# A change to a kernel

A Trainium2 kernel in Tile for eight cores. Each change is traced through the code before it is run; then its result is given, and at the end why.

## The inputs

From the reference program:

~~~python
kernel_name = 'mk_prb_d1_jaxref_r8_9fe5c6'
~~~

The reference program's inputs, by name, type and shape, before any split over the cores:

~~~text
L0_attn_x: bfloat16 [32, 256, 128]
L0_attn_Wq: bfloat16 [128, 128]
L0_attn_bq: bfloat16 [128]
L0_attn_Wk: bfloat16 [128, 128]
L0_attn_bk: bfloat16 [128]
L0_attn_Wv: bfloat16 [128, 128]
L0_attn_bv: bfloat16 [128]
L0_attn_Wo: bfloat16 [128, 128]
L0_attn_bo: bfloat16 [128]
L0_attn_Wt: bfloat16 [128, 1]
L0_attn_bt: bfloat16 [1]
L0_attn_Wg: bfloat16 [128, 128]
L0_attn_bg: bfloat16 [128]
L0_ffn_weight: bfloat16 [128, 128]
~~~

## The kernel

This version passes the check below.

~~~python
import math
import numpy as np
import ml_dtypes
from concourse import mybir
import concourse.bass as bass
A = mybir.ActivationFunctionType
O = mybir.AluOpType
X = mybir.AxisListType.X
F32 = mybir.dt.float32
F16 = mybir.dt.float16
BF = mybir.dt.bfloat16
I32 = mybir.dt.int32
I16 = mybir.dt.int16
PSUM = bass.MemoryType.PSUM
NB = 4
H = 16
T = 60.0
GZ = 1.0 / (256 * 0.318)
Z0 = 0.74
D0 = 0.12
D1 = 0.03
OFF3 = 30720 * D0 / 1024
OFF5 = 31232 * D1 / 512
LN2 = math.log(2.0)
BIG = 8.0
B16 = math.log(1.0 - 2.0 ** -12)
def input_shard_spec():
    return {"L0_attn_x": (("core_a", "core_b", "hbm"), None, None)}
def _constants():
    p = np.arange(128)
    eye = np.eye(128, dtype=np.float32)
    head = p // 8
    bm = (head[:, None] == head[None, :]) / 256.0
    m16 = (head[:, None] == np.arange(16)[None, :]) / 256.0
    sel = np.where((p[:, None] % 16) == np.arange(16)[None, :], -0.5, 0.0)
    av16 = np.full((128, 128), 1 / 512.0)
    c16 = np.concatenate([eye, bm, m16, sel, av16], 1).astype(np.float16)
    col = np.zeros((4, 32), np.float32)
    blk = np.zeros((4, 32), np.float32)
    for j in range(4):
        col[j, j] = 1.0
        blk[j, 8 * j:8 * j + 8] = 1.0
    rep = lambda a: np.broadcast_to(a.reshape(1, -1), (128, 128))
    cbf = np.concatenate([
        eye, -(BIG / 2) * eye, rep(col) * 2.0 ** -105, rep(col) * 2.0 ** -109, rep(col) * 0.5, rep(blk),
    ], 1).astype(ml_dtypes.bfloat16)
    c32 = np.concatenate([
        eye, np.broadcast_to(np.arange(9.0)[None, :], (128, 9)), ((p[:, None] // 8) % 8 == np.arange(8)[None, :]),
    ], 1).astype(np.float32)
    return c16, cbf, c32
def kernel(tc, ins, outs):
    nc = tc.nc
    g = lambda n: ins["L0_attn_" + n]
    c16_d, cbf_d, c32_d = (nc.inline_tensor(np.ascontiguousarray(a), name=n) for a, n in zip(_constants(), ("c16_d", "cbf_d", "c32_d")))
    nc.scalar.preload_act_table_set("natural_log_exp_and_others")
    from contextlib import ExitStack
    with ExitStack() as es:
        cp = es.enter_context(tc.tile_pool(name="cp", bufs=1))
        pb = es.enter_context(tc.tile_pool(name="pb", bufs=4))
        wk = es.enter_context(tc.tile_pool(name="wk", bufs=4))
        gr = es.enter_context(tc.tile_pool(name="gr", bufs=6))
        sc = es.enter_context(tc.tile_pool(name="sc", bufs=5, space=PSUM))
        ms = es.enter_context(tc.tile_pool(name="ms", bufs=3, space=PSUM))
        xs = cp.tile([128, NB, 2, 128], BF, name="xs")
        nc.sync.dma_start(out=xs[:, 0], in_=g("x")[0].rearrange("(p t) d -> p t d", t=2))
        c16 = cp.tile([128, 416], F16, name="c16")
        nc.sync.dma_start(out=c16[:], in_=c16_d[:, :])
        Vps = [cp.tile([128, 2, 16, 32], BF, name="Vp%d" % i) for i in range(NB)]
        W = cp.tile([128, 512], BF, name="W")
        bias = cp.tile([1, 5, 128], BF, name="bias")
        for i, n in enumerate(("q", "k", "v", "g")):
            nc.scalar.dma_start(out=W[:, 128 * i:128 * i + 128], in_=g("W" + n)[:, :])
        for i, n in enumerate(("q", "k", "v", "g", "o")):
            nc.sync.dma_start(out=bias[:, i], in_=g("b" + n)[None, :])
        for b in range(1, NB):
            nc.sync.dma_start(out=xs[:, b], in_=g("x")[b].rearrange("(p t) d -> p t d", t=2))
        cbf = cp.tile([128, 768], BF, name="cbf")
        c32 = cp.tile([128, 145], F32, name="c32")
        nc.sync.dma_start(out=cbf[:], in_=cbf_d[:, :])
        nc.sync.dma_start(out=c32[:], in_=c32_d[:, :])
        Wo = cp.tile([128, 128], BF, name="Wo")
        Wf = cp.tile([128, 128], BF, name="Wf")
        Wt = cp.tile([128, 1], BF, name="Wt")
        bt = cp.tile([128, 1], BF, name="bt")
        nc.gpsimd.dma_start(out=Wo[:], in_=g("Wo")[:, :])
        nc.gpsimd.dma_start(out=Wf[:], in_=ins["L0_ffn_weight"][:, :])
        nc.gpsimd.dma_start(out=Wt[:], in_=g("Wt")[:, :])
        nc.gpsimd.dma_start(out=bt[:], in_=g("bt")[None, :].to_broadcast([128, 1]))
        for v in Vps:
            nc.gpsimd.memset(v[:], 0.0)
        id16, bm, m16, sel = c16[:, 0:128], c16[:, 128:256], c16[:, 256:272], c16[:, 272:288]
        idb, nbig = cbf[:, 0:128], cbf[:, 128:256]
        oh3, oh5, oh1, blk = (cbf[:, 256 + 128 * i:384 + 128 * i].rearrange("p (j c) -> p j c", j=4) for i in range(4))
        id32, io9, hm8, avg = c32[:, 0:128], c32[:, 128:137], c32[:, 137:145], c16[:, 288:416]
        ones = cp.tile([1, 128], BF, name="ones")
        nc.vector.memset(ones[:], 1.0)
        consts = cp.tile([128, 8], F32, name="consts")
        for i, v in enumerate((1e-5, 8 * LN2, 1.0)):
            nc.vector.memset(consts[:, i:i + 1], v)
        c_eps, c_8ln2, c_1 = (consts[:, i:i + 1] for i in range(3))
        sf = cp.tile([128, 128], F16, name="sf")
        nc.scalar.activation(sf[:], Wf[:], A.Sign)
        sfp = sc.tile([128, 128], F16, name="sfp", tag="sc")
        nc.tensor.transpose(sfp[:], sf[:], id16)
        SF = cp.tile([128, 128], F16, name="SF")
        nc.vector.tensor_tensor(SF[:], sfp[:], id16, O.add)
        wtr = cp.tile([128, 128], F32, name="wtr")
        nc.vector.tensor_copy(wtr[:], Wt[:].to_broadcast([128, 128]))
        st = [dict() for _ in range(NB)]
        free = [1] * 3
        def acquire():
            while not free:
                yield
            free.pop()
        def ptile(b, shape, dt, name):
            return sc.tile(shape, dt, name=name, tag="sc")
        def prologue(b):
            s = st[b]
            bs = wk.tile([128, 2, 6], F32, name="bs")
            mv = wk.tile([128, 2, 2], F32, name="mv")
            for t in range(2):
                nc.vector.bn_stats(bs[:, t], xs[:, b, t])
                nc.vector.bn_aggr(mv[:, t], bs[:, t])
            rs = wk.tile([128, 2], F32, name="rs")
            nc.scalar.activation(rs[:], mv[:, :, 1], A.Ln, bias=c_eps)
            nc.scalar.activation(rs[:], rs[:], A.Exp, scale=-0.5)
            yield
            xn = wk.tile([128, 2, 128], F16, name="xn")
            for t in range(2):
                nc.vector.tensor_scalar(xn[:, t], xs[:, b, t], mv[:, t, 0:1], rs[:, t:t + 1], O.subtract, O.mult)
            yield
            xp = ptile(b, [128, 2, 128], F16, name="xp")
            for t in range(2):
                nc.tensor.transpose(xp[:, t], xn[:, t], id16)
            s["xnT"] = xnT = pb.tile([128, 2, 128], F16, name="xnT")
            xsum = wk.tile([128, 1], F32, name="xsum")
            nc.scalar.activation(xnT[:], xp[:], A.Copy, accum_out=xsum[:])
            yield
            n2 = wk.tile([128, 2, 32], F32, name="n2")
            s["eg"] = eg = pb.tile([128, 2, 128], F32, name="eg")
            s["Vp"] = Vp = Vps[b]
            pq = wk.tile([128, 2, 256], F32, name="pq")
            pv = wk.tile([128, 2, 128], BF, name="pv")
            sq = wk.tile([128, 2, 256], F32, name="sq")
            for t in range(2):
                pj = ptile(b, [128, 512], F32, name="pj")
                nc.tensor.matmul(pj[:], lhsT=xnT[:, t], rhs=W[:], start=True, stop=False)
                nc.tensor.matmul(pj[:], lhsT=ones[:], rhs=bias[:, 0:4], start=False, stop=True)
                nc.scalar.copy(pq[:, t], pj[:, 0:256])
                nc.vector.tensor_copy(pv[:, t], pj[:, 256:384])
                nc.scalar.activation(eg[:, t], pj[:, 384:512], A.Exp, scale=-1.0)
                yield
            nc.vector.tensor_tensor(sq[:], pq[:], pq[:], O.mult)
            tp = ptile(b, [128, 1], F32, name="tp")
            nc.tensor.matmul(tp[:], lhsT=wtr[:], rhs=xsum[:], start=True, stop=True)
            tl = wk.tile([128, 1], F32, name="tl")
            nc.vector.scalar_tensor_tensor(tl[:], tp[:], -1 / 256.0, bt[:], O.mult, O.subtract)
            for j in range(4):
                vi = pv[:].rearrange("p t (i j d) -> p j t i d", i=4, j=4)[:, j]
                vo = Vp[:].rearrange("p t (i j) c -> p j t i c", j=4)[:, j, :, :, 8 * j:8 * j + 8]
                for t in range(2):
                    nc.gpsimd.tensor_copy(vo[:, t], vi[:, t])
            yield
            nc.vector.tensor_reduce(n2[:], sq[:].rearrange("p t (h d) -> p t h d", d=8), X, O.add)
            rn = wk.tile([128, 2, 32], F32, name="rn")
            nc.vector.tensor_scalar(rn[:], n2[:], 1e-24, None, O.max)
            yield
            nc.scalar.activation(rn[:], rn[:], A.Ln, scale=65536.0)
            nc.scalar.activation(rn[:], rn[:], A.Exp, scale=-0.5, bias=c_8ln2)
            nc.scalar.activation(tl[:], tl[:], A.Exp)
            yield
            qr = wk.tile([128, 2, 128], F16, name="qr")
            kr = wk.tile([128, 2, 129], F16, name="kr")
            nc.gpsimd.memset(kr[:, :, 128:129], 1.0)
            hd = lambda ap: ap.rearrange("p (h d) -> p h d", d=8)
            for t in range(2):
                rb = rn[:, t].unsqueeze(2).to_broadcast([128, 32, 8])
                nc.vector.tensor_tensor(hd(kr[:, t, 0:128]), hd(pq[:, t, 128:256]), rb[:, 16:32], O.mult)
                nc.vector.tensor_tensor(hd(qr[:, t]), hd(pq[:, t, 0:128]), rb[:, 0:16], O.mult)
            nc.vector.tensor_scalar(tl[:], tl[:], 1.0, None, O.add)
            nc.vector.reciprocal(tl[:], tl[:])
            nc.vector.tensor_scalar(tl[:], tl[:], 0.5, None, O.add)
            s["rt"] = rt = pb.tile([128, 1], F32, name="rt")
            nc.vector.reciprocal(rt[:], tl[:])
            s["ft"] = ft = pb.tile([128, 1], F32, name="ft")
            nc.vector.tensor_scalar(ft[:], tl[:], -B16, -BIG / 2 - 2e-6, O.mult, O.add)
            yield
            kp = ptile(b, [128, 2, 2, 128], F16, name="kp")
            for t in range(2):
                nc.tensor.transpose(kp[:, 0, t], kr[:, t, 0:128], id16)
                nc.tensor.transpose(kp[:, 1, t], qr[:, t], id16)
            kq = pb.tile([128, 2, 256], F16, name="kq")
            nc.vector.tensor_copy(kq[:], kp[:].rearrange("p x t c -> p x (t c)"))
            s["kT"] = kT = kq[:, 0]
            gm = ptile(b, [128, 129], F32, name="gm")
            for t in range(2):
                nc.tensor.matmul(gm[:], lhsT=kr[:, t, 0:128], rhs=kr[:, t], start=t == 0, stop=t == 1)
            gs = wk.tile([128, 144], F16, name="gs")
            nc.vector.tensor_tensor(gs[:, 0:128], gm[:, 0:128], bm, O.mult)
            kb = wk.tile([128, 1], F32, name="kb")
            nc.vector.tensor_copy(kb[:], gm[:, 128:129])
            nc.vector.tensor_scalar(gs[:, 128:144], m16, kb[:], None, O.mult)
            yield
            yield
            s["q8T"] = q8T = pb.tile([128, 8, 256], F16, name="q8T")
            for j in range(8):
                nc.vector.tensor_scalar(q8T[:, j], kq[:, 1], hm8[:, j:j + 1], None, O.mult)
            yp = ptile(b, [128, 2, 144], F32, name="yp")
            for t in range(2):
                nc.tensor.matmul(yp[:, t], lhsT=kq[:, 1, 128 * t:128 * t + 128], rhs=gs[:], start=True, stop=True)
            ty = wk.tile([128, 2, 128], F32, name="ty")
            nc.vector.tensor_tensor(ty[:], yp[:, :, 0:128], qr[:], O.mult)
            e2 = wk.tile([128, 2, 16], F32, name="e2")
            nc.vector.tensor_reduce(e2[:], ty[:].rearrange("p t (h d) -> p t h d", d=8), X, O.add)
            mu = wk.tile([128, 2, 16], F32, name="mu")
            nc.vector.tensor_copy(mu[:], yp[:, :, 128:144])
            m2 = wk.tile([128, 2, 16], F32, name="m2")
            nc.vector.tensor_tensor(m2[:], mu[:], mu[:], O.mult)
            nc.vector.tensor_tensor(e2[:], e2[:], m2[:], O.subtract)
            nc.vector.tensor_scalar(e2[:], e2[:], 1e-8, None, O.max)
            yield
            sd = wk.tile([128, 2, 16], F32, name="sd")
            nc.scalar.activation(sd[:], e2[:], A.Ln)
            nc.scalar.activation(sd[:], sd[:], A.Exp, scale=0.5)
            yield
            s["t"] = t0 = pb.tile([128, 32], F32, name="t0")
            nc.vector.scalar_tensor_tensor(t0[:], sd[:].rearrange("p t h -> p (t h)"), Z0, mu[:].rearrange("p t h -> p (t h)"), O.mult, O.add)
            sdh = wk.tile([128, 2, 16], F16, name="sdh")
            nc.vector.tensor_copy(sdh[:], sd[:])
            ap_ = ptile(b, [128, 8], F32, name="ap_")
            k = 0
            for t in range(2):
                for a in range(2):
                    nc.tensor.matmul(ap_[:], lhsT=avg, rhs=sdh[:, t, 8 * a:8 * a + 8], start=k == 0, stop=k == 3)
                    k += 1
            av = wk.tile([128, 8], F32, name="av")
            nc.vector.tensor_copy(av[:], ap_[:])
            ib = wk.tile([128, 8], F32, name="ib")
            nc.vector.reciprocal(ib[:], av[:])
            s["be3"] = be3 = pb.tile([128, 8], F32, name="be3")
            s["be5"] = be5 = pb.tile([128, 8], F32, name="be5")
            nc.vector.tensor_scalar(be3[:], ib[:], 1024 / D0, None, O.mult)
            nc.gpsimd.tensor_scalar(be5[:], ib[:], 512 / D1, None, O.mult)
            s["avx"] = avx = pb.tile([128, 32], F32, name="avx")
            nc.vector.tensor_copy(avx[:].rearrange("p (g c) -> p g c", c=8), av[:].unsqueeze(1).to_broadcast([128, 4, 8]))
            tv = wk.tile([128, 32], F32, name="tv")
            nc.vector.scalar_tensor_tensor(tv[:], avx[:], -OFF3, t0[:], O.mult, O.add)
            split_t(b, tv)
            nc.gpsimd.tensor_scalar(eg[:], eg[:], 1e18, None, O.min)
            yield
        def gate(b):
            eg = st[b]["eg"]
            nc.scalar.activation(eg[:], eg[:], A.Ln, bias=c_1)
            nc.scalar.activation(eg[:], eg[:], A.Exp, scale=-1.0)
        def split_t(b, t):
            s = st[b]
            s["hl"] = hl = pb.tile([128, 2, 32], F16, name="hl")
            tv = t[:].rearrange("p (t h) -> p t h", t=2)
            nc.vector.tensor_copy(hl[:, :, 0:16], tv)
            nc.vector.tensor_tensor(hl[:, :, 16:32], tv, hl[:, :, 0:16], O.subtract)
        def fold_t(b, tp):
            hl = st[b]["hl"]
            tp = tp.rearrange("p (t c) -> p t c", t=2)
            for t in range(2):
                for i in range(4):
                    nc.tensor.matmul(tp[32 * i:32 * i + 32, t], lhsT=hl[:, t], rhs=id16, start=t == 0, stop=t == 1,
                                     skip_group_check=True, tile_position=(0, 32 * i))
            tT = wk.tile([128, 256], F16, name="tT")
            nc.scalar.copy(tT[:], tp.rearrange("p t c -> p (t c)"))
            return tT
        def scores(b, pr, tT):
            s = st[b]
            S = [sc.tile([128, 512], F32, name="S", tag="sc") for _ in range(2)]
            for a in range(2):
                r = slice(64 * a, 64 * a + 64)
                nc.tensor.matmul(S[a][:], lhsT=sel[r, pr + 8 * a:pr + 8 * a + 1].to_broadcast([64, 128]),
                                 rhs=tT[r, :].unsqueeze(1).to_broadcast([64, 2, 256]), start=True, stop=False)
            for kt in range(2):
                for a in range(2):
                    r = slice(64 * a, 64 * a + 64)
                    nc.tensor.matmul(S[a][:, 256 * kt:256 * kt + 256], lhsT=s["kT"][r, 128 * kt:128 * kt + 128],
                                     rhs=s["q8T"][r, pr], start=False, stop=kt == 1)
            return S
        def count(C, pr, w, oh):
            for kt in range(2):
                for a in range(2):
                    h = pr + 8 * a
                    i, j = h // 4, h % 4
                    nc.tensor.matmul(C[32 * i:32 * i + 32, 0:256], lhsT=oh[:, j], rhs=w[:, a, 256 * kt:256 * kt + 256],
                                     start=(j == 0 and kt == 0), stop=(j == 3 and kt == 1), tile_position=(0, 32 * i))
        def evac(C):
            cs = wk.tile([128, 2, 128], F32, name="cs")
            nc.scalar.copy(cs[:].rearrange("p t c -> p (t c)"), C[:, 0:256])
            return cs
        def to_rows(C, cs):
            ct = C[:, 256:512].rearrange("p (t c) -> p t c", t=2)
            for t in range(2):
                nc.tensor.transpose(ct[:, t], cs[:, t], id32)
            return ct.rearrange("p t (i c) -> p (t i) c", c=32)[:, :, 0:4]
        def multi_count_pass(b, n):
            s = st[b]
            yield from acquire()
            C = ms.tile([128, 512], F32, name="C", tag="ms")
            tT = fold_t(b, C[:, 256:512])
            yield
            be, oh, msk = (s["be3"], oh3, 0x7C00) if n == 3 else (s["be5"], oh5, 0x7E00)
            def front(pr):
                S = scores(b, pr, tT)
                w = gr.tile([128, 2, 512], I16, name="w")
                for a in range(2):
                    nc.scalar.activation(w[:, a], S[a][:], A.Relu, scale=be[:, pr:pr + 1])
                nc.vector.tensor_scalar(w[:], w[:], msk, None, O.bitwise_and)
                return w
            w = front(0)
            yield
            for pr in range(8):
                nw = front(pr + 1) if pr < 7 else None
                count(C, pr, w[:].bitcast(BF), oh)
                w = nw
                yield
            cs = evac(C)
            yield
            cv = to_rows(C, cs)
            yield
            xi = wk.tile([128, 32], I32, name="xi")
            nc.vector.tensor_copy(xi[:].rearrange("p (a b) -> p a b", b=4), cv)
            free.append(1)
            D = wk.tile([128, n, 32], I32, name="D%d" % n)
            bits = 8 if n == 3 else 4
            nc.vector.tensor_scalar(D[:, 0], xi[:], 16, None, O.arith_shift_right)
            for k in range(1, n):
                sh = bits * (n - 1 - k)
                if sh:
                    nc.vector.tensor_scalar(D[:, k], xi[:], sh, 2 ** bits - 1, O.arith_shift_right, O.bitwise_and)
                else:
                    nc.vector.tensor_scalar(D[:, k], xi[:], 2 ** bits - 1, None, O.bitwise_and)
            yield
            ld = wk.tile([128, n - 1, 32], F32, name="ld%d" % n)
            li = wk.tile([128, n - 1, 32], I32, name="li%d" % n)
            nc.vector.tensor_scalar(ld[:], D[:, 1:n], 1.0, None, O.add)
            nc.vector.tensor_scalar(li[:], ld[:].bitcast(I32), -1.0, float(0x7EF311C0), O.mult, O.add)
            ld = li[:].bitcast(F32)
            Cm = wk.tile([128, n, 32], F32, name="Cm%d" % n)
            nc.vector.tensor_copy(Cm[:, 0], D[:, 0])
            for k in range(1, n):
                nc.vector.tensor_tensor(Cm[:, k], Cm[:, k - 1], D[:, k], O.add)
            e = wk.tile([128, 32], F32, name="e")
            nc.vector.tensor_scalar(e[:], Cm[:, 0], T, -2 * T, O.max, O.add)
            nc.vector.scalar_tensor_tensor(e[:], Cm[:, n - 1], T, e[:], O.min, O.add)
            yield
            u = wk.tile([128, n - 1, 32], F32, name="u%d" % n)
            nc.vector.scalar_tensor_tensor(u[:], Cm[:, 1:n], 0.5 - T, ld, O.add, O.mult)
            nc.vector.tensor_scalar(u[:], u[:], 0.0, 1.0, O.max, O.min)
            if n == 5:
                nc.vector.tensor_tensor(u[:, 0:2], u[:, 0:2], u[:, 2:4], O.add)
            nc.vector.tensor_tensor(u[:, 0], u[:, 0], u[:, 1], O.add)
            dd = D0 if n == 3 else D1
            nc.vector.scalar_tensor_tensor(e[:], e[:], GZ / dd, u[:, 0], O.mult, O.add)
            nc.vector.tensor_scalar(e[:], e[:], -(n - 1) / 2.0, dd, O.add, O.mult)
            nc.vector.tensor_tensor(e[:], e[:], s["avx"][:], O.mult)
            tn = pb.tile([128, 32], F32, name="tn%d" % n)
            nc.vector.tensor_tensor(tn[:], s["t"][:], e[:], O.add)
            s["t"] = tn
            if n == 3:
                tv = wk.tile([128, 32], F32, name="tv")
                nc.vector.scalar_tensor_tensor(tv[:], s["avx"][:], -OFF5, tn[:], O.mult, O.add)
                split_t(b, tv)
            else:
                split_t(b, tn)
            yield
        def exact_pass(b):
            s = st[b]
            yield from acquire()
            C = ms.tile([128, 512], F32, name="C", tag="ms")
            tT = fold_t(b, C[:, 256:512])
            yield
            cand = wk.tile([128, 2, 16, 9], F32, name="cand")
            nc.vector.tensor_scalar(cand[:, :, :, 0], s["t"][:].rearrange("p (t h) -> p t h", t=2), BIG / 2, None, O.add)
            def front(pr):
                S = scores(b, pr, tT)
                m = gr.tile([128, 2, 512], BF, name="m")
                for a in range(2):
                    nc.scalar.activation(m[:, a], S[a][:], A.Sign)
                return m
            m = front(0)
            yield
            for pr in range(8):
                nm = front(pr + 1) if pr < 7 else None
                count(C, pr, m, oh1)
                Bt = [sc.tile([128, 2, 256], F32, name="Bt", tag="sc") for _ in range(2)]
                hs = [(a, pr + 8 * a, slice(64 * a, 64 * a + 64)) for a in range(2)]
                for t in range(2):
                    for a, h, r in hs:
                        nc.tensor.matmul(Bt[a][:, t], lhsT=s["q8T"][r, pr, 128 * t:128 * t + 128], rhs=s["kT"][r, :],
                                         start=t == 0, stop=False, skip_group_check=True)
                for a, h, r in hs:
                    for t in range(2):
                        for kt in range(2):
                            nc.tensor.matmul(Bt[a][:, t, 128 * kt:128 * kt + 128],
                                             lhsT=m[:, a, 256 * kt + 128 * t:256 * kt + 128 * t + 128],
                                             rhs=nbig, start=False, stop=(t == 1 and kt == 1), skip_group_check=True)
                for a, h, r in hs:
                    for t in range(2):
                        nc.vector.max(cand[:, t, h, 1:9], Bt[a][:, t])
                m = nm
                yield
            cs = evac(C)
            yield
            cv = to_rows(C, cs)
            yield
            mi = wk.tile([128, 32], F32, name="mi")
            nc.vector.tensor_scalar(mi[:].rearrange("p (a b) -> p a b", b=4), cv, -1.0, -64.0, O.mult, O.add)
            free.append(1)
            nc.vector.tensor_scalar(mi[:], mi[:], 0.0, 8.0, O.max, O.min)
            oh = wk.tile([128, 32, 9], F32, name="oh")
            nc.vector.tensor_tensor(oh[:], io9.unsqueeze(1).to_broadcast([128, 32, 9]), mi[:].unsqueeze(2).to_broadcast([128, 32, 9]), O.is_equal)
            nc.vector.tensor_tensor(oh[:], oh[:], cand[:].rearrange("p t h c -> p (t h) c"), O.mult)
            tf = pb.tile([128, 32], F32, name="tf")
            nc.vector.tensor_reduce(tf[:], oh[:], X, O.add)
            nc.vector.tensor_scalar(tf[:], tf[:], s["ft"][:], None, O.add)
            split_t(b, tf)
            yield
        def final_pass(b):
            s = st[b]
            yield from acquire()
            nd = ms.tile([128, 2, 256], F32, name="nd", tag="ms")
            tT = fold_t(b, nd[:, 1])
            yield
            gate(b)
            def front(pr):
                S = scores(b, pr, tT)
                E = gr.tile([128, 2, 512], F16, name="E")
                for a in range(2):
                    nc.scalar.activation(E[:, a], S[a][:], A.Exp, scale=s["rt"][:])
                P = gr.tile([128, 2, 512], F16, name="P")
                nc.vector.tensor_scalar(P[:], E[:], 1.0, None, O.is_ge)
                nc.vector.tensor_tensor(P[:], P[:], E[:], O.mult)
                return P
            P = front(0)
            yield
            for pr in range(8):
                nP = front(pr + 1) if pr < 7 else None
                for kt in range(2):
                    for w in range(2):
                        for a in range(2):
                            h = pr + 8 * a
                            i, j = h // 4, h % 4
                            nc.tensor.matmul(nd[32 * i:32 * i + 32, w],
                                             lhsT=(s["Vp"][:, kt, h] if w == 0 else blk[:, j]),
                                             rhs=P[:, a, 256 * kt:256 * kt + 256], start=(j == 0 and kt == 0 and w == 0),
                                             stop=(j == 3 and kt == 1), skip_group_check=True,
                                             tile_position=(0, 32 * i))
                P = nP
                yield
            rd = wk.tile([128, 256], F32, name="rd")
            nc.scalar.activation(rd[:], nd[:, 1], A.Ln)
            nc.scalar.activation(rd[:], rd[:], A.Exp, scale=-1.0)
            aT = wk.tile([128, 256], BF, name="aT")
            nc.vector.tensor_tensor(aT[:], nd[:, 0], rd[:], O.mult)
            free.append(1)
            yield
            yield
            UR = sc.tile([128, 2, 2, 128], F32, name="UR", tag="sc")
            for t in range(2):
                u, r = UR[:, 0, t], UR[:, 1, t]
                kw = dict(skip_group_check=True)
                nc.tensor.matmul(u, lhsT=aT[:, 128 * t:128 * t + 128], rhs=Wo[:], start=t == 0, stop=False, **kw)
                nc.tensor.matmul(u, lhsT=ones[:], rhs=bias[:, 4], start=False, stop=False, **kw)
                nc.tensor.matmul(u, lhsT=s["xnT"][:, t], rhs=nid16[:], start=False, stop=False, **kw)
                nc.tensor.matmul(r, lhsT=s["xnT"][:, t], rhs=SF[:], start=False, stop=False, **kw)
                nc.tensor.matmul(r, lhsT=idb, rhs=xs[:, b, t], start=False, stop=t == 1, **kw)
            yield
            gu = wk.tile([128, 2, 128], F32, name="gu")
            nc.vector.tensor_tensor(gu[:], UR[:, 0], s["eg"][:], O.mult)
            ob = pb.tile([128, 256], BF, name="ob")
            nc.vector.tensor_tensor(ob[:], gu[:].rearrange("p t c -> p (t c)"), UR[:, 1].rearrange("p t c -> p (t c)"), O.add)
            s["ob"] = ob
        def send(b):
            every = pb.tile([128, 8, 256], BF, name="every")
            ob = st[b]["ob"]
            with tc.collective(replica_groups=[list(range(8))], shared_outs=[every[:]], sems=1) as cc:
                (recv,) = cc.sems
                cc.remote_dma_broadcast_einops(every[:], ob[:], remote_sem=recv, repeat="R p f -> S p R f")
                cc.wait_inc(recv, 16, acquire=[every[:]])
            ov = outs[0].rearrange("(r b) (p t) d -> b p r (t d)", b=4, t=2)
            nc.sync.dma_start(out=ov[b], in_=every[:])
        nid16 = cp.tile([128, 128], F16, name="nid16")
        nc.vector.tensor_scalar(nid16[:], id16, -1.0, None, O.mult)
        def batch(b):
            yield from multi_count_pass(b, 3)
            yield from multi_count_pass(b, 5)
            yield from exact_pass(b)
            yield from final_pass(b)
            send(b)
        def stream(b):
            yield from prologue(b)
            yield from batch(b)
        live = [[stream(b), 8 * b] for b in range(NB)]
        rnd = 0
        while live:
            for e in list(live):
                if rnd >= e[1]:
                    try:
                        next(e[0])
                    except StopIteration:
                        live.remove(e)
            rnd += 1
~~~

## The check

Each version is built for the chip and then run in the instruction-level simulator with its race detector on. The run must end, and the outputs must be finite and agree with the reference within bounds. A version can fail by a data race, a semaphore race, a deadlock, NaN or inf, wrong values, a read of memory that it has not written, or a refusal by the build. The simulator fills memory that was never written with NaN and refuses most reads of bytes that still belong to an earlier tile. Tile gives a tile its slot at its first write; tiles of one tag take their slots in the order in which the code first writes them, while other ready work may be reordered; a deadlock over slots is found when the kernel is built.

## Change 1, to the kernel above

~~~diff
--- before.py
+++ after.py
@@ -106,7 +106,10 @@
         nc.vector.tensor_tensor(SF[:], sfp[:], id16, O.add)
         wtr = cp.tile([128, 128], F32, name="wtr")
         nc.vector.tensor_copy(wtr[:], Wt[:].to_broadcast([128, 128]))
-        st = [dict() for _ in range(NB)]
+        st = [dict(ob=cp.tile([128, 256], BF, name="ob%d" % b)) for b in range(NB)]
+        fl = cp.tile([128, NB, 32], F32, name="fl")
+        one32 = cp.tile([128, 1], F32, name="one32")
+        nc.vector.memset(one32[:], 1.0)
         free = [1] * 3
         def acquire():
             while not free:
@@ -350,13 +353,15 @@
             yield
             u = wk.tile([128, n - 1, 32], F32, name="u%d" % n)
             nc.vector.scalar_tensor_tensor(u[:], Cm[:, 1:n], 0.5 - T, ld, O.add, O.mult)
-            nc.vector.tensor_scalar(u[:], u[:], 0.0, 1.0, O.max, O.min)
+            lo, hi = (0.0, 1.0) if n == 3 else (0.25, 0.75)
+            nc.vector.tensor_scalar(u[:], u[:], lo, hi, O.max, O.min)
             if n == 5:
                 nc.vector.tensor_tensor(u[:, 0:2], u[:, 0:2], u[:, 2:4], O.add)
             nc.vector.tensor_tensor(u[:, 0], u[:, 0], u[:, 1], O.add)
             dd = D0 if n == 3 else D1
-            nc.vector.scalar_tensor_tensor(e[:], e[:], GZ / dd, u[:, 0], O.mult, O.add)
-            nc.vector.tensor_scalar(e[:], e[:], -(n - 1) / 2.0, dd, O.add, O.mult)
+            gain = 1.0 if n == 3 else 2.0
+            nc.vector.scalar_tensor_tensor(e[:], e[:], GZ / dd / gain, u[:, 0], O.mult, O.add)
+            nc.vector.tensor_scalar(e[:], e[:], -(n - 1) / 2.0 * (gain * lo + gain * hi) / gain, dd * gain, O.add, O.mult)
             nc.vector.tensor_tensor(e[:], e[:], s["avx"][:], O.mult)
             tn = pb.tile([128, 32], F32, name="tn%d" % n)
             nc.vector.tensor_tensor(tn[:], s["t"][:], e[:], O.add)
@@ -411,22 +416,58 @@
             mi = wk.tile([128, 32], F32, name="mi")
             nc.vector.tensor_scalar(mi[:].rearrange("p (a b) -> p a b", b=4), cv, -1.0, -64.0, O.mult, O.add)
             free.append(1)
-            nc.vector.tensor_scalar(mi[:], mi[:], 0.0, 8.0, O.max, O.min)
             oh = wk.tile([128, 32, 9], F32, name="oh")
             nc.vector.tensor_tensor(oh[:], io9.unsqueeze(1).to_broadcast([128, 32, 9]), mi[:].unsqueeze(2).to_broadcast([128, 32, 9]), O.is_equal)
             nc.vector.tensor_tensor(oh[:], oh[:], cand[:].rearrange("p t h c -> p (t h) c"), O.mult)
             tf = pb.tile([128, 32], F32, name="tf")
             nc.vector.tensor_reduce(tf[:], oh[:], X, O.add)
+            nc.vector.tensor_scalar(fl[:, b], tf[:], BIG / 2 - 1.1, None, O.is_lt)
             nc.vector.tensor_scalar(tf[:], tf[:], s["ft"][:], None, O.add)
+            s["tf"] = tf
             split_t(b, tf)
             yield
-        def final_pass(b):
+        def repair():
+            fp = sc.tile([1, NB, 32], F32, name="fp", tag="sc")
+            nc.tensor.matmul(fp[:].rearrange("p b c -> p (b c)"), lhsT=one32[:], rhs=fl[:].rearrange("p b c -> p (b c)"), start=True, stop=True)
+            fi = cp.tile([1, NB, 32], I32, name="fi")
+            nc.vector.tensor_copy(fi[:], fp[:])
+            fb = cp.tile([1, 8], F32, name="fb")
+            nc.vector.tensor_reduce(fb[:, 0:NB], fp[:], X, O.add)
+            nc.vector.tensor_reduce(fb[:, NB:NB + 1], fb[:, 0:NB], X, O.add)
+            fbi = cp.tile([1, 8], I32, name="fbi")
+            nc.vector.tensor_copy(fbi[:, 0:NB + 1], fb[:, 0:NB + 1])
+            load = lambda ap: nc.values_load(ap, min_val=0, max_val=NB * 32 * 128)
+            with tc.If(load(fbi[0:1, NB:NB + 1]) > 0):
+                for b in range(NB):
+                    s = st[b]
+                    with tc.If(load(fbi[0:1, b:b + 1]) > 0):
+                        for th in range(32):
+                            t, h = th // 16, th % 16
+                            r = slice(64 * (h // 8), 64 * (h // 8) + 64)
+                            with tc.If(load(fi[0:1, b, th:th + 1]) > 0):
+                                sp = sc.tile([128, 256], F32, name="sp", tag="sc")
+                                nc.tensor.matmul(sp[:], lhsT=s["q8T"][r, h % 8, 128 * t:128 * t + 128], rhs=s["kT"][r, :], start=True, stop=True)
+                                ss = wk.tile([128, 256], F32, name="ss")
+                                nc.vector.tensor_copy(ss[:], sp[:])
+                                m8 = wk.tile([128, 8], F32, name="m8")
+                                for k in range(8):
+                                    nc.vector.max(m8[:], ss[:])
+                                    if k < 7:
+                                        nc.vector.match_replace(ss[:], m8[:], ss[:], -BIG)
+                                nc.vector.tensor_scalar(s["tf"][:, th:th + 1], m8[:, 7:8], s["ft"][:], BIG / 2, O.add, O.add)
+                        split_t(b, s["tf"])
+                        if b < NB - 1:
+                            for _ in final_pass(b, True):
+                                pass
+        def final_pass(b, again=False):
             s = st[b]
-            yield from acquire()
+            if not again:
+                yield from acquire()
             nd = ms.tile([128, 2, 256], F32, name="nd", tag="ms")
             tT = fold_t(b, nd[:, 1])
             yield
-            gate(b)
+            if not again:
+                gate(b)
             def front(pr):
                 S = scores(b, pr, tT)
                 E = gr.tile([128, 2, 512], F16, name="E")
@@ -457,7 +498,8 @@
             nc.scalar.activation(rd[:], rd[:], A.Exp, scale=-1.0)
             aT = wk.tile([128, 256], BF, name="aT")
             nc.vector.tensor_tensor(aT[:], nd[:, 0], rd[:], O.mult)
-            free.append(1)
+            if not again:
+                free.append(1)
             yield
             yield
             UR = sc.tile([128, 2, 2, 128], F32, name="UR", tag="sc")
@@ -472,9 +514,8 @@
             yield
             gu = wk.tile([128, 2, 128], F32, name="gu")
             nc.vector.tensor_tensor(gu[:], UR[:, 0], s["eg"][:], O.mult)
-            ob = pb.tile([128, 256], BF, name="ob")
+            ob = s["ob"]
             nc.vector.tensor_tensor(ob[:], gu[:].rearrange("p t c -> p (t c)"), UR[:, 1].rearrange("p t c -> p (t c)"), O.add)
-            s["ob"] = ob
         def send(b):
             every = pb.tile([128, 8, 256], BF, name="every")
             ob = st[b]["ob"]
@@ -486,15 +527,13 @@
             nc.sync.dma_start(out=ov[b], in_=every[:])
         nid16 = cp.tile([128, 128], F16, name="nid16")
         nc.vector.tensor_scalar(nid16[:], id16, -1.0, None, O.mult)
-        def batch(b):
+        def stream(b):
+            yield from prologue(b)
             yield from multi_count_pass(b, 3)
             yield from multi_count_pass(b, 5)
             yield from exact_pass(b)
-            yield from final_pass(b)
-            send(b)
-        def stream(b):
-            yield from prologue(b)
-            yield from batch(b)
+            if b < NB - 1:
+                yield from final_pass(b)
         live = [[stream(b), 8 * b] for b in range(NB)]
         rnd = 0
         while live:
@@ -505,3 +544,9 @@
                     except StopIteration:
                         live.remove(e)
             rnd += 1
+        repair()
+        for b in range(NB - 1):
+            send(b)
+        for _ in final_pass(NB - 1):
+            pass
+        send(NB - 1)
~~~

### Trace

**Step 1. The hunks, in order.**
- `st` now holds `ob` tiles from `cp` (`ob0` to `ob3`, [128, 256] BF). New `fl` [128, 4, 32] F32 and `one32` [128, 1].
- `multi_count_pass`: clamp limits `lo, hi`, a `gain`, and changed constants for n = 5. No new buffers.
- `exact_pass`: the clamp of `mi` goes; `fl[:, b]` is written; `tf` (pb) is kept in `s["tf"]`.
- New `repair()`: PSUM `fp` and `sp` (tag sc), `fi`, `fb`, `fbi` (cp), `ss`, `m8` (wk), nested `tc.If` blocks, a call of `split_t`, and `final_pass(b, True)` for b < 3.
- `final_pass` gets `again`, which skips `acquire`, `gate` and `free.append`. `ob` is now `s["ob"]`.
- Streams 0 to 2 run `final_pass`; stream 3 stops after `exact_pass`. Then come `repair()`, sends 0 to 2, `final_pass(3)` and send 3.

**Step 2. Names and permanent tiles.** `ob%d` gives four distinct tags, so `bufs=1` is no obstacle. Each `ob` is written whole by `tensor_tensor(ob[:], ...)` in an unconditional `final_pass` before its `send`. For b = 0 to 2 the repair may write it again, in the same tile. The four slices of `fl` are written by the four exact passes, so `rhs=fl[...]` reads 128 written columns. `one32` has its memset.

**Step 3. Does the n = 5 arithmetic stay centred?** For n = 3, lo = 0, hi = 1, gain = 1: the offset is -(2)/2 · 1 = -1, as before. For n = 5 four terms lie in [0.25, 0.75], so their sum lies in [1, 3]. The offset is -2 · (0.5 + 1.5)/2 = -2, and the factor is 0.06. The range is ±0.06, the same as (0..4) - 2 times 0.03. The tail term is GZ/dd/2 multiplied by dd·2, again GZ. Only the interpolation steepens. Closed.

**Step 4. What does the lost clamp of `mi` do?** `oh1` carries 0.5, so C = above - 128 and mi = 64 - above. Values 0 to 8 pick one candidate. At above = 66, mi = -2, `is_equal` gives nine zeros and tf = 0. Column 0 holds t + 4 and columns 1 to 8 hold (score below threshold) + 4. Normalised vectors give scores in about [-1, 1], so a good tf is at least about 3, while the test is `BIG / 2 - 1.1` = 2.9. A miss is flagged. A half-integer from a zero sign is flagged too. `fl` is written before `tf` gets `ft` added.

**Step 5. The flag sums.** `fp` is [1, 128] F32, 512 bytes in one bank; lhsT [128, 1] and rhs [128, 128] are SBUF operands and both F32. The reductions write `fb[:, 0:4]` and then column 4. `fbi` copies exactly columns 0:5. The largest sum, 16384, equals `max_val`. `fi[0:1, b, th]` counts up to 128. No unwritten column is read.

**Step 6. The slow repair of one head.** Take b = 0, th = 0: t = 0, h = 0, r = 0:64, slab 0, columns 0:128. th = 19: t = 1, h = 3, r = 0:64, columns 128:256. th = 31: t = 1, h = 15, r = 64:128, slab 7. These match `Bt` in `exact_pass`. Eight `max` calls with seven replacements by -8 leave ranks 57 to 64 in `m8`, so `m8[:, 7:8]` is rank 64. That is what mi = 64 - above selects. Adding `ft` and BIG/2 undoes the -BIG/2 in `ft`. Only `max` reads `ss` in the last trip, and in-place replacement has equal patterns. Values are right for repaired rows and equivalent for the others.

**Step 7. Lifetimes across the repair.** `kq`, `q8T`, `rt`, `ft`, `eg`, `xnT`, `tf` each have one tile per batch under their tag in `pb`, bufs = 4. Four batches fill four slots, so nothing is evicted. `eg` is gated once, in the first final pass. For b = 3 the gate runs in the late `final_pass(3)`. PSUM: sc 5 + ms 3 = 8 banks, and all `C` and `nd` users have been traced to their last read before the repair. No slot cycle appears.

**Step 8. `hl`, which has several tiles per batch.** `split_t` does `s["hl"] = hl = pb.tile([128, 2, 32], F16, name="hl")` at every call, in Python, at trace time. The main streams make four calls per batch, 16 in all; the last is batch 3's exact pass. The repair then makes calls 17 to 20, each under `with tc.If(load(fbi[0:1, b:b + 1]) > 0)`. For b = 0, 1, 2 the new tile is read by `fold_t` inside the same If, via `final_pass(b, True)`. That closes on either branch.

For b = 3 the condition `if b < NB - 1` keeps the final pass out of the If. Yet `s["hl"]` is rebound to tile 20 whatever the runtime value. Later `final_pass(NB - 1)` runs, without condition, `tT = fold_t(b, nd[:, 1])`, whose `hl = st[b]["hl"]` and `lhsT=hl[:, t]` read tile 20. Who writes tile 20 when the flag sum of batch 3 is 0? Only the two `nc.vector` lines of that `split_t`, which are skipped. Tile 16, which holds the right thresholds, is no longer named by any reader.

**Step 9. What lies in tile 20's slot when the branch is skipped?** The slots are four. If they rotate, call 20 falls on call 16's slot, and the bytes would even be right in value, but they belong to tile 16, never rewritten under tile 20. With another pick they may hold another batch's thresholds. Either way they are an earlier tile's bytes, which the check refuses. The skip needs a core with no miss in batch 3. The window is 9 ranks, 56 to 64, aimed at T = 60, over 4096 rows × heads, and the steps of 0.03 deviations are about 2.4 ranks. A miss is rare; that all eight cores miss in batch 3 is unlikely.

**Step 10. Remaining places.** `tf` for b = 3 is written in place under the If and was fully written before it, so it is sound on both branches. `ob` is sound likewise. Added SBUF is `ss` 4 × 1 KiB plus small tiles; `ob` merely moves. In `match_replace` and `max` all operands are SBUF and start at partition 0. How a register load behaves under nested blocks is not printed, and the Trainium skill does not say.

**Step 11. Weighing.** Arithmetic, flags and the repaired ranks hold. The one fault found is the conditional first write of batch 3's `hl` with an unconditional read. It is met in `fold_t` of the last final pass on any core whose batch 3 has no miss. The forecast is a refused read of another tile's bytes. What stays open is whether every core enters the branch, or whether slot reuse hides the ownership.

Verdict before the run: it reads memory that it has not written, or goes out of bounds (chance of passing: 34 in 100).

### Result

The version read memory that it had not written, or went out of bounds.

~~~text
concourse.bass_interp.WorkerFailure: Worker process crashed during simulation: 1 (exit code 1), 2 (exit code 1), 3 (exit code 1), 4 (exit code 1), 5 (exit code 1), 6 (exit code 1), 7 (exit code 1), 8 (exit code 1)
Worker 1 raised RuntimeError: Attempt to read data for sbuf tensor hl_9225 (id: 770) accessed memory that's potentially conflicting with
- hl_3810 (line 260, id: 438)
(The other workers' errors are in this exception's `raised`, and on stderr.)
~~~

## Trying a fix

Step 8 found this fault. `hl_9225` is likely its tile 20, read by batch 3's last `fold_t`; `hl_3810`, likely tile 16, still owns those bytes when the arm is skipped. A repair can write batch 3's new `hl` on both branches, from whatever `tf` then holds.

~~~diff
--- before.py
+++ after.py
@@ -456,6 +456,6 @@
                                         nc.vector.match_replace(ss[:], m8[:], ss[:], -BIG)
                                 nc.vector.tensor_scalar(s["tf"][:, th:th + 1], m8[:, 7:8], s["ft"][:], BIG / 2, O.add, O.add)
-                        split_t(b, s["tf"])
                         if b < NB - 1:
+                            split_t(b, s["tf"])
                             for _ in final_pass(b, True):
                                 pass
@@ -548,4 +548,5 @@
         for b in range(NB - 1):
             send(b)
+        split_t(NB - 1, st[NB - 1]["tf"])
         for _ in final_pass(NB - 1):
             pass
~~~

Batch 3's `hl` is now written unconditionally after the Ifs, from a `tf` that `exact_pass` wrote whole and the arm may amend. The other three `hl` tiles stay written and read inside one arm. The count of `hl` tiles remains 20 and no space is added. The remaining risk is a fault after the old stopping point, in the last final pass or the sends, or wrong values from the altered n = 5 step; both seem small. Chance of passing: 80 in 100.

The patched version passed the check.

The run confirms that batch 3's `hl`, written on both branches from `tf`, ends the refused read; it does not show that any arm was taken, and the patched version was not run on a chip. The patch cures the fault, gives up no part of the change and moves batch 3's `split_t` out of its arm to a place after the Ifs. The calls for b = 0, 1, 2 need no mending, as writer and reader share an arm. Which tiles the message named stays a likelihood.

## Why change 1 failed

The rule that decides the case: a tile whose only writes stand under a runtime `tc.If` is written only if the arm runs, while the Python name that leads to it is rebound in any case. The check's text supplies the rest: the simulator refuses most reads of bytes that still belong to an earlier tile. Before the change every `split_t` and the `fold_t` that read its tile stood unconditionally in one stream. If the owner is batch 3's exact-pass tile, a chip would find the right thresholds; another owner would give stale ones. The chip effect is therefore unclear.

The trace in hindsight. The forecast was right, and step 8 decided it. Recounted: four `split_t` calls per batch, 16 in the streams, 4 in `repair()`; mi = 0 to 8 stands for 64 to 56 scores above the threshold; 128 · 32 = 4096 rows × heads; `match_replace` runs seven times.

Step 9's rotation was a guess about the builder. A rough count, assuming that ids count SBUF tiles, gives 3 + 2·32·4 + 3·20 + 4 = 323 from the sixteenth `hl` to the twentieth, against 332 between the ids; the end of stream 2's final pass would fit the rest, so rotation is likely. How many cores skip the branch is known at most for worker 1, since no text is printed for the other seven.

Step 10 left register loads under nested blocks open. The patched version built and passed in the simulator, but nothing printed shows that any of its branches was taken, so that point stays open.

To carry over. When a helper that allocates a tile and rebinds a Python name is called under a runtime `tc.If`, check every later read through that name outside that arm for the path where the branch is skipped.
